# A change to a kernel

A Trainium2 kernel in raw Bass. Each change is traced through the code before it is run; then its result is given, and at the end why.

## The kernel

This version passes the check below. Parts that the changes do not touch are left out, as marked.

~~~python
from contextlib import ExitStack
import math
import numpy as np
import concourse.bass as bass
from concourse import mybir
ALU = mybir.AluOpType
ACT = mybir.ActivationFunctionType
AX = mybir.AxisListType
F32 = mybir.dt.float32
F16 = mybir.dt.float16
BF16 = mybir.dt.bfloat16
I32 = mybir.dt.int32
P = 128
# ... lines 14 to 16 left out
SCALE_FLOOR = 1e-5
# ... lines 18 to 23 stand in the diff
        self.rows = slice(0, 4) if half is None else slice(2 * half, 2 * half + 2)
        self.columns = slice(128 * self.rows.start, 128 * self.rows.stop)
        self.tiles = range(self.rows.start, self.rows.stop)
        self.last_part = 1 if half is None else half
        self.number = buffers * loop + offset
# ... lines 29 to 31 left out
        self.made = self.number + (1 if buffers == 1 else 0)
    def other(self, distance):
        return Batch(self.loop, self.offset + distance, self.buffers)
# ... lines 35 to 37 left out
def count(per_batch, batch, done):
# ... lines 39 to 80 stand in the diff
    ("z", 1, 0, 0, 0), ("qintT", 1, 1, 0, 0), ("z", 1, 1, 1, 0),
]
SCALAR_CLOSING = [
    ("x1T", 2, None, 0), ("load_res", 1, None, 0), ("x1T", 2, None, 1), ("round_x", 2, None, 0), ("round_x", 2, None, 1),
    ("round_x", 2, None, 2), ("round_x", 2, None, 3), ("qintT", 2, None, 0), ("x1T", 1, 0, 0), ("x1T", 1, 1, 1), ("round_x", 1, 0, 0),
# ... lines 86 to 92 stand in the diff
    ("x1_moments", 1, 0), ("z", 2, None, 1), ("x1_make", 1, 1), ("x1_stats", 1, 1), ("x1_moments", 1, 1), ("z_stats", 2, None),
# ... lines 94 to 105 left out
]
# ... lines 107 to 113 stand in the diff
            first = 0 if max(age[0:2]) <= max(age[1:3]) else 1
# ... lines 115 to 120 left out
BANK = bank_table()
def closing_banks():
    table = {}
    for stage, back, half, part, _ in TENSOR_CLOSING:
        key = stage, (half or 0) if stage == "qintT" else part, back
        if stage in PARTS and key not in table:
# ... lines 127 to 130 left out
def bank_of(stage, part, b):
# ... lines 132 to 137 stand in the diff
OFF_UNITS = (
# ... lines 139 to 143 left out
SPLITS = (("q", 0), ("k", 0), ("k", 1), ("q", 1))
# ... lines 145 to 161 left out
):
    B, S, D = x.shape
    LAT = W_down.shape[1]
    H = 16
    HD = D // H
    DC = D // P
    T = S // P
    HQ = H // 4
# ... lines 170 to 174 left out
    VDIM = HD + 1
# ... lines 176 to 178 left out
    with ExitStack() as ctx:
        def sb(name, shape, dt=F32):
            return ctx.enter_context(nc.sbuf_tensor(name, shape, dt))
        def sem(name):
            return ctx.enter_context(nc.semaphore(name))
        scores_ps = ctx.enter_context(nc.psum_tensor("scores_ps", [P, 4, S], F32))
        heads_ps = ctx.enter_context(nc.psum_tensor("heads_ps", [P, S], F32))
        misc_ps = ctx.enter_context(nc.psum_tensor("misc_ps", [P, 3, S], F32))
        def tokens(bank):
            return whole(bank).rearrange("p (t n) -> p t n", t=2)
# ... lines 189 to 195 left out
        def decay_of(tile):
            return decay[:, (T - 1 - tile) * P:(T - 1 - tile) * P + S]
# ... lines 198 to 209 stand in the diff
        edges = sb("edges", [P, 2, EDGE])
# ... lines 211 to 218 left out
        fast_ok = sb("fast_ok", [P, 1], I32)
# ... lines 220 to 227 stand in the diff
        q_rep = sb("q_rep", [P, PAIRS, 2, EDGE], F16)
        k_rep = sb("k_rep", [P, PAIRS, 2, EDGE], F16)
        v_sb = sb("v_sb", [P, 2, T, H * VDIM + W32 - VDIM])
        diagonal = sb("diagonal", [P, 2, 4, S])
        probs = sb("probs", [P, 2, 4, T, S])
        heads = sb("heads", [P, HQ, S])
        heads_c = sb("heads_c", [P, HQ // 2, S])
# ... lines 235 to 238 left out
        x1 = sb("x1", [P, 2, T, D])
# ... lines 240 to 259 left out
        den_dram = nc.dram_tensor("den_scratch", [2, 4, HQ, S], F32, kind="Internal").ap()
# ... lines 261 to 271 left out
        v_quad = probs[:, 0, 3].rearrange("p a n -> p (a n)")[:, 0:T * VQ].rearrange("p (t w) -> p t w", t=T)
# ... lines 273 to 278 stand in the diff
        wk = weight_in(x_res[:])
# ... lines 280 to 286 left out
        w_latT = out_sb[:].rearrange("p t n -> p (t n)")[0:LAT, DC * D:DC * D + D]
        squares = heads[:].rearrange("p a n -> p (a n)")[:, 0:3 * DC * D].rearrange("p (w c n) -> p w c n", w=3, c=DC)
        ones = ffn[:].rearrange("p t n -> p (t n)")[:, 0:P]
# ... lines 290 to 296 stand in the diff
        ws_half = xscale_inv[:, 0:DC]
        ws_neg_half = xscale_inv[:, DC:2 * DC]
        FIRST, SECOND, REST = 4, 7, 6
        first_loaded, second_loaded, rest_loaded, constants = map(sem, ("first_loaded", "second_loaded", "rest_loaded", "constants"))
        ffn_loaded = sem("ffn_loaded")
        setup_dve, setup_pe, setup_act = map(sem, ("setup_dve", "setup_pe", "setup_act"))
        x_loaded = sem("x_loaded")
        res_loaded, out_stored = sem("res_loaded"), sem("out_stored")
        ln_stats, ln_moments, ln_eps_added, ln_rstd, ln_ready = (
            {n: sem(f"ln{n}_{what}") for n in ln} for what in ("stats_done", "moments_done", "eps_added", "rstd_done", "ready"))
# ... lines 307 to 315 stand in the diff
            "z_var_scaled", "z_rstd", "z_shift", "square_ready", "ws_steps", "g_max_raw"))
        den_ready, heads_compacted = sem("den_ready"), sem("heads_compacted")
# ... lines 318 to 338 left out
        def run_pipeline(eng, iteration, enter_loop=None):
            def one(i):
                iteration(0, i, {group: 0 <= i + distance < B for group, distance in DISTANCE_OF.items()})
# ... lines 342 to 348 stand in the diff
                iteration(loop, 5, everything)
            for i in range(B - 2, B):
                one(i)
        def closing(back, half=None):
            return Batch(0, B - back, 2, half, back)
        @block.sync
# ... lines 355 to 361 stand in the diff
                (edges[:, FALL, :], c_decay[0:1, T * P:T * P + EDGE].to_broadcast([P, EDGE])),
# ... lines 363 to 382 left out
            def pack_den(b):
                sp.wait_ge(den_gathered, count(64, b, 64))
                packed = den_dram[0].rearrange("a g (s c) -> (a g s) c", s=8)
# ... lines 386 to 391 stand in the diff
# ... lines 392 to 429 left out
            def iteration(loop, offset, present):
# ... lines 431 to 438 stand in the diff
                store_k(b, 0)
# ... lines 440 to 464 left out
        def _(pe):
# ... lines 466 to 477 left out
            def xT_stage(b, part, piece):
# ... lines 479 to 482 left out
                ins.then_inc(in_psum["xT"], 1)
# ... lines 484 to 529 stand in the diff
                pe.wait_ge(x1n_ready, b.done)
                bank = claim("x1T", part, b)
# ... lines 532 to 591 left out
            def pv(b, quad, kt):
# ... lines 593 to 598 left out
                for g in range(4):
                    at = (4 * quad + g) * VDIM
                    ins = mm(heads_ps[W32 * g:W32 * (g + 1), :], v_sb[:, b.slot, kt, at:at + W32],
# ... lines 602 to 608 stand in the diff
                for h in range(STEPS):
                    if own:
                        if h == 0:
                            pe.wait_ge(rep_spread[0], 16 * SPREADS * (b.number + 1))
# ... lines 613 to 626 stand in the diff
# ... lines 627 to 648 left out
            def weight_norms():
                pe.wait_ge(setup_act, 1)
                for w in range(3):
# ... lines 652 to 657 stand in the diff
                pe.wait_ge(setup_dve, 3)
# ... lines 659 to 665 left out
            def opening_batch(b):
                turn_weights()
                latent_weights()
# ... lines 669 to 679 stand in the diff
# ... lines 680 to 686 left out
            def fast_path():
                run_pipeline(pe, iteration, enter_loop)
                for stage, back, half, part, piece in TENSOR_CLOSING:
# ... lines 690 to 702 stand in the diff
                        for g in range(4):
# ... lines 704 to 717 left out
                            for kt in range(T):
# ... lines 719 to 725 stand in the diff
        def _(act):
            def x1T_take(b, part):
                act.wait_ge(in_psum["x1T"], part_count("x1T", b, part))
                if b.half is not None:
# ... lines 730 to 735 stand in the diff
                nc.scalar.dma_start(x_in[:], x_tok[b.number]).then_inc(x_loaded, 16)
            def load_res(b, part):
# ... lines 738 to 740 left out
            def round_x(b, t):
# ... lines 742 to 745 left out
                ins = nc.scalar.activation(ffn[:, t, :], tokens(bank_of("xh", t // 2, b))[:, t % 2, :], ACT.Identity, bias=magic[:],
                                           scale=xscale_inv[:, t:t + 1])
                if t % 2:
                    ins.then_inc(taken["xh"], 1)
# ... lines 750 to 756 stand in the diff
# ... lines 757 to 763 left out
            def diag_exp(b, quad):
# ... lines 765 to 767 left out
                nc.scalar.activation(dst, src, ACT.Exp, scale=EXP_SCALE).then_inc(diag_probs, 1)
            def iteration(loop, offset, present):
# ... lines 770 to 778 stand in the diff
                        diag_exp(b, h // 8)
            def opening_batch(b):
# ... lines 781 to 790 stand in the diff
# ... lines 791 to 796 left out
            def general_path():
                with act.Fori(0, B) as i:
                    b = Batch(i, 0, 1)
                    act.wait_ge(out_stored, OPEN + 16 * b.number)
                    act.wait_ge(rep_spread[0], 16 * SPREADS)
# ... lines 802 to 808 stand in the diff
                                .then_inc(taken["q"], 1)
# ... lines 810 to 828 left out
        def _(pool):
# ... lines 830 to 877 left out
            def split(b, name, c):
                at = SPLITS.index((name, c))
                hl = q_hl if name == "q" else k_hl
                src = weighted[:, at % 2]
                pool.wait_ge(high_done, count(len(SPLITS), b, at + 1))
                nc.gpsimd.tensor_tensor(hl[:, c, 1], src, hl[:, c, 0], ALU.subtract).then_inc(split_done, 1)
# ... lines 884 to 887 left out
            def add_out(b):
# ... lines 889 to 897 left out
# ... lines 898 to 914 stand in the diff
                split(b, *SPLITS[3])
# ... lines 916 to 927 left out
        def _(dve):
# ... lines 929 to 952 left out
            def x_moments(b):
# ... lines 954 to 969 stand in the diff
                v.tensor_copy(y_sb[:, 2 * part:2 * part + 2, :], tokens(bank_of("y", part, b))).then_inc(taken["y"], 1)
            def heads_take(b, hq):
# ... lines 972 to 976 left out
            def weigh(b, name, part):
                at = SPLITS.index((name, part))
                dve.wait_ge(in_psum[name], part_count(name, b, part))
# ... lines 980 to 986 stand in the diff
                ins.then_inc(taken[name], 1)
                dve.wait_ge(taken[name], part_count(name, b, part))
                if not (isinstance(b.number, int) and b.number == 0):
                    dve.wait_ge(rep_spread[part], 16 * SPREADS * b.number)
                hl = q_hl if name == "q" else k_hl
                v.tensor_copy(hl[:, part, 0], weighted[:, at % 2]).then_inc(high_done, 1)
# ... lines 993 to 1017 left out
                    v.tensor_tensor(x1_hl[:, 1, :, b.columns], tokens(bank_of("x1T", part, b)), x1_hl[:, 0, :, b.columns], ALU.subtract)\
                        .then_inc(taken["x1T"], 1)
                    return
                v.tensor_tensor(x1_hl[:, 1, part, :], whole(bank_of("x1T", part, b)), x1_hl[:, 0, part, :], ALU.subtract)\
# ... lines 1022 to 1025 left out
                    ins = v.tensor_reduce(absmax[:, 2 * part:2 * part + 2], tokens(bank_of("xh", part, b)), AX.X, ALU.max,
                                          apply_absolute_value=True)
# ... lines 1028 to 1045 left out
                ln_stats_of(4, b, ffn[:])
# ... lines 1047 to 1054 stand in the diff
                quad, two = divmod(pair, 2)
# ... lines 1056 to 1061 left out
            def iteration(loop, offset, present):
                b = Batch(loop, offset, 2)
                own, post_a = present["own"], present["a"]
# ... lines 1065 to 1073 stand in the diff
                dve.wait_ge(ws_steps, 1)
# ... lines 1075 to 1105 left out
            def path_choice():
# ... lines 1107 to 1111 left out
                dve.wait_ge(ws_steps, 10)
# ... lines 1113 to 1119 stand in the diff
                v.tensor_copy(fast_ok[:], within_all).then_inc(setup_dve, 1)
            def opening_batch(b):
# ... lines 1122 to 1126 left out
                dve.wait_ge(setup_pe, 1)
# ... lines 1128 to 1135 stand in the diff
                weigh(b, "q", 0)
# ... lines 1137 to 1239 left out
~~~

## The check

Each version is built for the chip and then run in the instruction-level simulator with its race detector on. The run must end, and the outputs must be finite and agree with the reference within bounds. A version can fail by a data race, a semaphore race, a deadlock, NaN or inf, wrong values, a read of memory that it has not written, or a refusal by the build. The simulator fills memory that was never written with NaN and refuses most reads of bytes that still belong to an earlier tile. The race detector takes semaphore waits and drains, with what follows from them, as order. Queue order serves between TensorE's matmuls and transposes, except in the row-tile case below; on another engine it does not order a compute instruction's write after an earlier compute instruction's read, whatever the distance. It also counts as data races, when nothing orders them, two engines on one PSUM bank and 32-partition quadrant, reads included; two matmuls from different row tiles of one tiling mode into one bank and quadrant; and two Pool instructions in which different Q7 cores both read or both write the same 16 partitions, the cores being counted from each operand's start partition. A wait on an engine's compute instruction covers its earlier compute instructions. Most reads of SBUF or PSUM bytes last written under another tensor's name are refused, padding included.

## Change 1, to the kernel above

~~~diff
--- before.py
+++ after.py
@@ -18,6 +18,8 @@
 MAGIC = 1.5 * 2.0 ** 23
 K_GAIN = 16.0
 SCORE_BOUND, OPERAND_BOUND, VALUE_BOUND = 80.0, 512.0, 8.0
+W_GAIN = 2.0 ** 10
+WEIGHT_BOUND = 32.0
 class Batch:
     def __init__(self, loop, offset, buffers, half=None, back=None):
         self.loop, self.offset, self.buffers, self.half, self.back = loop, offset, buffers, half, back
@@ -39,42 +41,43 @@
     return per_batch * batch.number + done
 PARTS = {"xT": 2, "x1T": 2, "lat": 1, "xh": 2, "q": 2, "k": 2, "qintT": 1, "y": 2, "z": 2, "v": 2}
 DISTANCE_OF = {"load": 2, "pre": 1, "own": 0, "a": -1, "b": -2, "c": -3}
-GROUP = {
-    **dict.fromkeys(("load_x", "x_stats", "x_moments", "x_apply"), "load"),
-    **dict.fromkeys(("xT", "lat", "q", "k", "v", "q_split", "k_split"), "pre"),
-    **dict.fromkeys(("heads", "pv"), "own"),
-    **dict.fromkeys(("pv_end", "heads_end", "load_res", "den_invert", "heads_normalize", "y", "y_stats", "y_moments", "rstd2"), "a"),
-    **dict.fromkeys(("x1_make", "x1_stats", "x1_moments", "rstd3", "x1_apply", "x1T", "x1_low", "xh", "act_scales",
-                     "round_x", "quantize", "qintT"), "b"),
-    **dict.fromkeys(("z", "z_stats", "z_moments", "rstd4", "add_out"), "c"),
-}
-DISTANCE = {stage: DISTANCE_OF[group] for stage, group in GROUP.items()}
+PRE = ("xT", "lat", "q", "k", "v")
 STEPS = 32
 TENSOR_STEPS = {
-    1: [("z", 0, 0), ("z", 1, 0), ("pv_end", 3, 0)], 3: [("xT", 0, 0), ("pv_end", 3, 1)], 5: [("xT", 1, 0), ("pv_end", 3, 2)],
-    7: [("pv_end", 3, 3), ("lat", 0, 0)], 9: [("q", 0, 0), ("q", 0, 1)], 11: [("pv", 0, 0), ("x1T", 0, 0)],
-    13: [("x1T", 1, 0), ("pv", 0, 1)], 15: [("k", 0, 0), ("pv", 0, 2), ("k", 1, 0), ("pv", 0, 3)], 17: [("v", 0, 0), ("xh", 0, 0)],
-    19: [("xh", 1, 0), ("pv", 1, 0)], 21: [("pv", 1, 1), ("pv", 1, 2)], 23: [("q", 1, 0), ("q", 1, 1), ("pv", 1, 3)],
-    25: [("y", 0, 0), ("y", 0, 1)], 27: [("pv", 2, 0), ("qintT", 0, 0)], 29: [("y", 1, 0), ("y", 1, 1)],
-    31: [("pv", 2, 1), ("pv", 2, 2), ("pv", 2, 3)],
+    1: [("z", 0, 0, "c"), ("z", 1, 0, "c"), ("pv", 3, 0, "a")], 3: [("xT", 0, 0, "pre"), ("pv", 3, 1, "a")],
+    5: [("xT", 1, 0, "pre"), ("pv", 3, 2, "a")], 7: [("pv", 3, 3, "a"), ("lat", 0, 0, "pre")], 9: [("q", 0, 0, "pre"), ("q", 0, 1, "pre")],
+    11: [("pv", 0, 0, "own"), ("x1T", 0, 0, "b")], 13: [("x1T", 1, 0, "b"), ("pv", 0, 1, "own")],
+    15: [("k", 0, 0, "pre"), ("pv", 0, 2, "own"), ("k", 1, 0, "pre"), ("pv", 0, 3, "own")], 17: [("v", 0, 0, "pre"), ("xh", 0, 0, "b")],
+    19: [("xh", 1, 0, "b"), ("pv", 1, 0, "own")], 21: [("pv", 1, 1, "own"), ("pv", 1, 2, "own")],
+    23: [("q", 1, 0, "pre"), ("q", 1, 1, "pre"), ("pv", 1, 3, "own")], 25: [("y", 0, 0, "a"), ("y", 0, 1, "a")],
+    27: [("pv", 2, 0, "own"), ("qintT", 0, 0, "b")], 29: [("y", 1, 0, "a"), ("y", 1, 1, "a")],
+    31: [("pv", 2, 1, "own"), ("pv", 2, 2, "own"), ("pv", 2, 3, "own")],
 }
 SCALAR_STEPS = {
-    4: [("load_res", 0)], 12: [("x1T", 0)], 14: [("x1T", 1)], 15: [("load_x", 0)], 21: [("round_x", 0)],
-    22: [("round_x", 1), ("round_x", 2), ("round_x", 3)], 30: [("qintT", 0)],
+    4: [("load_res", 0, "a"), ("xT", 0, "pre")], 6: [("xT", 1, "pre")], 9: [("lat", 0, "pre")], 12: [("x1T", 0, "b")], 14: [("x1T", 1, "b")],
+    15: [("load_x", 0, "load")], 21: [("round_x", 0, "b")], 22: [("round_x", 1, "b"), ("round_x", 2, "b"), ("round_x", 3, "b")],
+    30: [("qintT", 0, "b")],
 }
 VECTOR_STEPS = {
-    1: [("z", 0), ("z", 1), ("x1_make",)], 2: [("xT", 0)], 5: [("x1_stats",), ("xT", 1), ("x1_moments",), ("z_stats",)],
-    8: [("heads_end", 3)], 10: [("lat", 0), ("q_split", 0), ("z_moments",)],
-    15: [("x1_low", 0), ("x1_low", 1), ("k_split", 0), ("den_invert",), ("k_split", 1)], 17: [("v", 0)],
-    18: [("heads", 0), ("act_scales",)], 20: [("v", 1), ("x_stats",), ("x_moments",), ("q_split", 1)], 25: [("heads", 1)],
-    26: [("quantize",)], 27: [("y", 0)], 28: [("y", 1), ("y_stats",), ("y_moments",), ("heads", 2)],
+    1: [("z", 0, "c"), ("z", 1, "c"), ("x1_make", "b")], 2: [("xT", 0, "pre")],
+    5: [("x1_stats", "b"), ("xT", 1, "pre"), ("x1_moments", "b"), ("z_stats", "c")], 8: [("heads", 3, "a")],
+    10: [("lat", 0, "pre"), ("q", 0, "pre"), ("z_moments", "c")],
+    15: [("x1_low", 0, "b"), ("x1_low", 1, "b"), ("k", 0, "pre"), ("den_invert", "a"), ("k", 1, "pre")], 17: [("v", 0, "pre")],
+    18: [("heads", 0, "own"), ("act_scales", "b")], 20: [("v", 1, "pre"), ("x_stats", "load"), ("x_moments", "load"), ("q", 1, "pre")],
+    25: [("heads", 1, "own")], 26: [("quantize", "b")], 27: [("y", 0, "a")],
+    28: [("y", 1, "a"), ("y_stats", "a"), ("y_moments", "a"), ("heads", 2, "own")],
 }
-POOL_STEPS = ["x1_apply", ("q", 0), "rstd4", "add_out", ("k", 0), "heads_normalize", ("k", 1), "x_apply", ("q", 1), "rstd2"]
-SYNC_STEPS = [("own", "spread", 1), ("a", "gather_den"), ("a", "pack_den"), ("pre", "store_q", 0), ("a", "compact", 1),
-              ("a", "return_den"), ("a", "spread_den"), ("pre", "store_k", 0), ("pre", "spread", 0), ("own", "compact", 0),
-              ("pre", "store_q", 1), ("pre", "store_k", 1), ("c", "store_out")]
+POOL_STEPS = [
+    ("x1_apply", "b"), ("q", 0, "pre"), ("rstd4", "c"), ("add_out", "c"), ("k", 0, "pre"), ("heads_normalize", "a"), ("k", 1, "pre"),
+    ("x_apply", "load"), ("q", 1, "pre"), ("rstd2", "a"),
+]
+SYNC_STEPS = [
+    ("own", "spread", 1), ("a", "gather_den"), ("a", "pack_den"), ("pre", "store_q", 0), ("a", "compact", 1), ("a", "return_den"),
+    ("a", "spread_den"), ("pre", "store_k", 0), ("pre", "spread", 0), ("own", "compact", 0), ("pre", "store_q", 1), ("pre", "store_k", 1),
+    ("c", "store_out"),
+]
 TENSOR_CLOSING = [
-    ("z", 3, None, 0, 0), ("pv_end", 1, None, 3, 0), ("pv_end", 1, None, 3, 1), ("pv_end", 1, None, 3, 2), ("pv_end", 1, None, 3, 3),
+    ("z", 3, None, 0, 0), ("pv", 1, None, 3, 0), ("pv", 1, None, 3, 1), ("pv", 1, None, 3, 2), ("pv", 1, None, 3, 3),
     ("z", 3, None, 1, 0), ("x1T", 2, None, 0, 0), ("x1T", 2, None, 1, 0), ("xh", 2, None, 0, 0), ("xh", 2, None, 1, 0),
     ("y", 1, 0, 0, 0), ("y", 1, 0, 0, 1), ("y", 1, 1, 1, 0), ("y", 1, 1, 1, 1), ("qintT", 2, None, 0, 0), ("z", 2, None, 0, 0),
     ("z", 2, None, 1, 0), ("x1T", 1, 0, 0, 0), ("x1T", 1, 1, 1, 0), ("xh", 1, 0, 0, 0), ("xh", 1, 1, 1, 0), ("qintT", 1, 0, 0, 0),
@@ -86,7 +89,7 @@
     ("round_x", 1, 0, 1), ("round_x", 1, 1, 2), ("round_x", 1, 1, 3), ("qintT", 1, 0, 0), ("qintT", 1, 1, 0),
 ]
 VECTOR_CLOSING = [
-    ("z", 3, None, 0), ("heads_end", 1, None, 3), ("x1_make", 2, None), ("z", 3, None, 1), ("x1_stats", 2, None),
+    ("z", 3, None, 0), ("heads", 1, None, 3), ("x1_make", 2, None), ("z", 3, None, 1), ("x1_stats", 2, None),
     ("x1_moments", 2, None), ("z_stats", 3, None), ("den_invert", 1, None), ("z_moments", 3, None), ("x1_low", 2, None, 0),
     ("x1_low", 2, None, 1), ("act_scales", 2, None), ("quantize", 2, None), ("y", 1, None, 0), ("y_stats", 1, 0), ("y_moments", 1, 0),
     ("y", 1, None, 1), ("y_stats", 1, 1), ("x1_make", 1, 0), ("y_moments", 1, 1), ("z", 2, None, 0), ("x1_stats", 1, 0),
@@ -107,7 +110,7 @@
 ORDER_ALL = [step for h in sorted(TENSOR_STEPS) for step in TENSOR_STEPS[h] if step[0] in PARTS]
 def bank_table():
     table, age = {}, [0, 0, 0]
-    for n, (stage, part, _) in enumerate(ORDER_ALL, 1):
+    for n, (stage, part, _, _) in enumerate(ORDER_ALL, 1):
         if (stage, part) in table:
             continue
         if stage in ("k", "v"):
@@ -132,6 +135,7 @@
     return BANK[stage, part] if b.back is None else CLOSING_BANK[stage, part, b.back]
 GENERAL_ORDER = {when: [step for name in names for step in ORDER_ALL if step[0] == name]
                  for when, names in (("before", ("xT", "lat", "q", "k", "v")), ("after", ("y", "x1T", "xh", "qintT", "z")))}
+PRODUCTS = ((0, 0), (0, 1), (1, 0))
 RATE = 0.01 * 0.01
 RISE, FALL = 0, 1
 EDGE = 384
@@ -198,12 +202,11 @@
         def columns(ver, tile, tiles=1):
             at = (tile - ver) * P
             return ver, slice(at, at + tiles * P)
-        wq = sb("wq", [P, DC, D])
+        wq_hl = sb("wq_hl", [P, 2, DC, D], F16)
         wo = sb("wo", [P, DC, D])
-        w_down = sb("w_down", [P, DC, LAT])
-        w_lat = sb("w_lat", [P, DC, LAT])
-        w_up_k = sb("w_up_k", [P, D])
-        w_up_v = sb("w_up_v", [P, D])
+        w_lat_hl = sb("w_lat_hl", [P, 2, DC, LAT], F16)
+        w_up_k_hl = sb("w_up_k_hl", [P, 2, D], F16)
+        w_up_v_hl = sb("w_up_v_hl", [P, 2, D], F16)
         ident = sb("ident", [P, P])
         ident_bf = sb("ident_bf", [P, P], BF16)
         hadamard = sb("hadamard", [P, P], F16)
@@ -220,8 +223,8 @@
         x_in = sb("x_in", [P, T, D])
         x_res = sb("x_res", [P, T, D])
         xn = sb("xn", [P, T, D])
-        xT = sb("xT", [P, DC, S])
-        latT = sb("latT", [P, S // 2])
+        xT_hl = sb("xT_hl", [P, 2, DC, S], F16)
+        latT_hl = sb("latT_hl", [P, 2, S // 2], F16)
         weighted = sb("weighted", [P, 2, SPAN])
         q_hl = sb("q_hl", [P, DC, 2, SPAN], F16)
         k_hl = sb("k_hl", [P, DC, 2, SPAN], F16)
@@ -273,6 +276,19 @@
         decay = probs[:, 1, 0].rearrange("p a n -> p (a n)")[:, 0:S + (T - 1) * P]
         block_scratch = probs[:, 1, 1].rearrange("p a n -> p (a n)")[:, 0:T * P].rearrange("p (t n) -> p t n", t=T)
         fall_head = probs[:, 1, 2].rearrange("p a n -> p (a n)")[:, 0:P]
+        xT = xT_hl[:].rearrange("p h c n -> p (h c n)").bitcast(F32).rearrange("p (c n) -> p c n", c=DC)
+        latT = latT_hl[:].rearrange("p h n -> p (h n)").bitcast(F32)
+        kept = diagonal[:].rearrange("p b g n -> p (b g n)")
+        at = 0
+        wq = kept[:, at:at + DC * D].rearrange("p (c n) -> p c n", c=DC)
+        at += DC * D
+        w_lat, w_down = (kept[:, at + w * DC * LAT:at + (w + 1) * DC * LAT].rearrange("p (c n) -> p c n", c=DC) for w in range(2))
+        at += 2 * DC * LAT
+        w_up_k, w_up_v = (kept[:, at + w * D:at + (w + 1) * D] for w in range(2))
+        at += 2 * D
+        sq_up = kept[:, at:at + 2 * D].rearrange("p (w n) -> p w n", w=2)
+        at += 2 * D
+        sq_lat = kept[:, at:at + DC * LAT].rearrange("p (c n) -> p c n", c=DC)
         def weight_in(buffer, at=0):
             flat = buffer.rearrange("p t n -> p (t n)")
             return flat[:, at:at + DC * D].rearrange("p (c n) -> p c n", c=DC)
@@ -290,7 +306,7 @@
         ws_wide = ffn[:].rearrange("p t n -> p (t n)")[:, P:P + DC * P].rearrange("p (c n) -> p c n", c=DC)
         norms = den_packed[:, 0:2 * H].rearrange("p (w h) -> p w h", w=2)
         norm_products = den_inv[:, 0:H]
-        within = heads_c[:].rearrange("p a n -> p (a n)")[:, 0:H + 3 * D]
+        within = x1[:].rearrange("p b t n -> p (b t n)")[:, 0:H + 4 * D]
         within_all = absmax[:, 0:1]
         ws_col = xscale[:, 0:DC]
         ws_sum = xscale[:, DC:2 * DC]
@@ -307,9 +323,11 @@
         in_psum = {s: sem(f"{s}_in_psum") for s in PARTS}
         taken = {s: sem(f"{s}_taken") for s in PARTS}
         def part_count(stage, b, part):
-            return PARTS[stage] * (b.made if GROUP[stage] == "pre" else b.number) + part + 1
+            return PARTS[stage] * (b.made if stage in PRE else b.number) + part + 1
         xn_ready, high_done, split_done, x1_high, x1_ready, x1n_ready = map(sem, (
             "xn_ready", "high_done", "split_done", "x1_high", "x1_ready", "x1n_ready"))
+        x_high, lat_high, heads_normed, heads_high = map(sem, ("x_high", "lat_high", "heads_normed", "heads_high"))
+        w_high, wq_low, w_low, w_lat_made, w_squared, w_scaled = map(sem, ("w_high", "wq_low", "w_low", "w_lat_made", "w_squared", "w_scaled"))
         absmax_ready, xscale_ready, inv_ready, qint_ready, ffn_normed, out_ready = map(sem, (
             "absmax_ready", "xscale_ready", "inv_ready", "qint_ready", "ffn_normed", "out_ready"))
         z_var_scaled, z_rstd, z_shift, square_ready, ws_steps, g_max_raw = map(sem, (
@@ -342,7 +360,7 @@
             everything = dict.fromkeys(DISTANCE_OF, True)
             for i in range(4):
                 one(i)
-            with eng.Fori(0, (B - 6) // 2) as loop:
+            with nc.Fori(0, (B - 6) // 2, engines=[eng.engine], head_slot={eng.engine: 0}) as loop:
                 if enter_loop is not None:
                     enter_loop(loop, Batch(loop, 4, 2))
                 iteration(loop, 4, everything)
@@ -355,7 +373,7 @@
         def _(sp):
             first = [
                 (wk, Wk.rearrange("(c p) n -> p c n", p=P)), (wv, Wv.rearrange("(c p) n -> p c n", p=P)),
-                (ident[:], c_ident), (w_down[:], W_down.rearrange("(c p) n -> p c n", p=P)),
+                (ident[:], c_ident), (w_down, W_down.rearrange("(c p) n -> p c n", p=P)),
             ]
             second = [
                 (edges[:, RISE, :], c_decay[P - 1:P, 0:EDGE].to_broadcast([P, EDGE])),
@@ -386,6 +404,8 @@
                 sp.dma_start(den_packed[:], packed).then_inc(den_ready, 16)
             def compact(b, half, heads_done, opened=0):
                 sp.wait_ge(heads_done, opened + count(HQ, b, 2 * (half + 1)))
+                if half == 0 and b.buffers == 2 and not (isinstance(b.number, int) and b.number == 0):
+                    sp.wait_ge(in_psum["y"], part_count("y", b.other(-1), 1))
                 for g in range(4):
                     row = 64 * half + HD * g
                     sp.dma_start(heads_c[row:row + HD], heads[W32 * g:W32 * g + HD, 2 * half:2 * half + 2, :])\
@@ -431,8 +451,6 @@
                 b = Batch(loop, offset, 2)
                 for group, step, *part in SYNC_STEPS:
                     if present[group]:
-                        if step == "compact" and part[0] == 0 and present["a"]:
-                            sp.wait_ge(in_psum["y"], part_count("y", b.other(-1), 1))
                         steps[step](b.other(DISTANCE_OF[group]), *part)
             def opening_batch(b):
                 store_q(b, 0)
@@ -484,46 +502,70 @@
             def lat_stage(b, part, piece):
                 bank = claim("lat", part, b)
                 pe.wait_ge(taken["xT"], part_count("xT", b, 1))
-                for c in range(DC):
-                    for half in range(2):
-                        ins = mm(misc_ps[LAT * half:LAT * (half + 1), bank, 0:S // 2], w_lat[:, c, :],
-                                 xT[:, c, half * S // 2:(half + 1) * S // 2], start=(c == 0), stop=(c == DC - 1))
+                if b.buffers == 1:
+                    for c in range(DC):
+                        for half in range(2):
+                            ins = mm(misc_ps[LAT * half:LAT * (half + 1), bank, 0:S // 2], w_lat[:, c, :],
+                                     xT[:, c, half * S // 2:(half + 1) * S // 2], start=(c == 0), stop=(c == DC - 1))
+                else:
+                    for c in range(DC):
+                        for n, (wh, xh) in enumerate(PRODUCTS):
+                            for half in range(2):
+                                ins = mm(misc_ps[LAT * half:LAT * (half + 1), bank, 0:S // 2], w_lat_hl[:, wh, c, :],
+                                         xT_hl[:, xh, c, half * S // 2:(half + 1) * S // 2], start=(c == 0 and n == 0),
+                                         stop=(c == DC - 1 and n == len(PRODUCTS) - 1))
                 ins.then_inc(in_psum["lat"], 1)
             def q_stage(b, part, piece):
                 if piece == 0:
                     claim("q", part, b)
                     pe.wait_ge(taken["xT"], part_count("xT", b, 1))
-                ins = mm(misc_ps[:, BANK["q", part], :], wq[:, piece, part * P:(part + 1) * P], xT[:, piece, :],
-                         start=(piece == 0), stop=(piece == DC - 1))
+                if b.buffers == 1:
+                    ins = mm(misc_ps[:, BANK["q", part], :], wq[:, piece, part * P:(part + 1) * P], xT[:, piece, :],
+                             start=(piece == 0), stop=(piece == DC - 1))
+                else:
+                    for n, (wh, xh) in enumerate(PRODUCTS):
+                        ins = mm(misc_ps[:, BANK["q", part], :], wq_hl[:, wh, piece, part * P:(part + 1) * P], xT_hl[:, xh, piece, :],
+                                 start=(piece == 0 and n == 0), stop=(piece == DC - 1 and n == len(PRODUCTS) - 1))
                 if piece == DC - 1:
                     ins.then_inc(in_psum["q"], 1)
             def k_stage(b, part, piece):
                 bank = claim("k", part, b)
                 claim("k", part, b, bank + 1)
                 pe.wait_ge(taken["lat"], part_count("lat", b, 0))
-                for half in range(2):
-                    rows = slice(LAT * half, LAT * (half + 1))
-                    ins = mm(misc_ps[:, bank + half, (1 - half) * S // 2:(2 - half) * S // 2], w_up_k[rows, part * P:(part + 1) * P],
-                             latT[rows, :], start=True, stop=True)
+                for n, (wh, lh) in enumerate(PRODUCTS if b.buffers == 2 else PRODUCTS[:1]):
+                    for half in range(2):
+                        rows = slice(LAT * half, LAT * (half + 1))
+                        out_k = misc_ps[:, bank + half, (1 - half) * S // 2:(2 - half) * S // 2]
+                        if b.buffers == 1:
+                            ins = mm(out_k, w_up_k[rows, part * P:(part + 1) * P], latT[rows, :], start=True, stop=True)
+                        else:
+                            ins = mm(out_k, w_up_k_hl[rows, wh, part * P:(part + 1) * P], latT_hl[rows, lh, :],
+                                     start=(n == 0), stop=(n == len(PRODUCTS) - 1))
                 ins.then_inc(in_psum["k"], 1)
             def v_stage(b, part, piece):
                 bank = claim("v", 0, b)
                 claim("v", 1, b, bank + 1)
                 pe.wait_ge(taken["lat"], part_count("lat", b, 0))
                 for n in range(2):
-                    for half in range(2):
-                        rows = slice(LAT * half, LAT * (half + 1))
-                        ins = mm(tokens(bank + half)[:, n, :], latT[rows, n * P:(n + 1) * P], w_up_v[rows, :], start=True, stop=True)
-                        if n == 1:
-                            ins.then_inc(in_psum["v"], 1)
+                    for m, (lh, wh) in enumerate(PRODUCTS if b.buffers == 2 else PRODUCTS[:1]):
+                        last = b.buffers == 1 or m == len(PRODUCTS) - 1
+                        for half in range(2):
+                            rows = slice(LAT * half, LAT * (half + 1))
+                            out_v = tokens(bank + half)[:, n, :]
+                            if b.buffers == 1:
+                                ins = mm(out_v, latT[rows, n * P:(n + 1) * P], w_up_v[rows, :], start=True, stop=True)
+                            else:
+                                ins = mm(out_v, latT_hl[rows, lh, n * P:(n + 1) * P], w_up_v_hl[rows, wh, :], start=(m == 0), stop=last)
+                            if n == 1 and last:
+                                ins.then_inc(in_psum["v"], 1)
             def y_stage(b, part, piece):
                 if piece == 0:
                     pe.wait_ge(heads_ready, b.done)
                     claim("y", part, b)
                 t = 2 * part + piece
+                out_y = tokens(bank_of("y", part, b))[:, piece, :]
                 for c in range(DC):
-                    ins = mm(tokens(bank_of("y", part, b))[:, piece, :], heads_c[:, c, t * P:(t + 1) * P], wo[:, c, :],
-                             start=(c == 0), stop=(c == DC - 1))
+                    ins = mm(out_y, heads_c[:, c, t * P:(t + 1) * P], wo[:, c, :], start=(c == 0), stop=(c == DC - 1))
                 if piece == 1:
                     ins.then_inc(in_psum["y"], 1)
             def x1T_stage(b, part, piece):
@@ -602,7 +644,7 @@
                              probs[:, quad % 2, g, kt, :], start=(kt == 0), stop=(kt == T - 1))
                 ins.then_inc(pv_done, 1)
             stages = {"xT": xT_stage, "lat": lat_stage, "q": q_stage, "k": k_stage, "v": v_stage, "y": y_stage,
-                      "x1T": x1T_stage, "xh": xh_stage, "qintT": qintT_stage, "z": z_stage, "pv": pv, "pv_end": pv}
+                      "x1T": x1T_stage, "xh": xh_stage, "qintT": qintT_stage, "z": z_stage, "pv": pv}
             def iteration(loop, offset, present):
                 b = Batch(loop, offset, 2)
                 own, post_a = present["own"], present["a"]
@@ -613,14 +655,14 @@
                         if h == STEPS // 2:
                             pe.wait_ge(rep_spread[1], 16 * SPREADS * (b.number + 1))
                         scores(b, h, not post_a)
-                    for stage, part, piece in TENSOR_STEPS.get(h, []):
-                        if present[GROUP[stage]]:
-                            stages[stage](b.other(DISTANCE[stage]), part, piece)
+                    for stage, part, piece, group in TENSOR_STEPS.get(h, []):
+                        if present[group]:
+                            stages[stage](b.other(DISTANCE_OF[group]), part, piece)
             def enter_loop(loop, b):
                 for held in holder[:3]:
                     await_taken(*held)
-                for stage, part, _ in ORDER_ALL:
-                    before = b.other(DISTANCE[stage] - 1)
+                for stage, part, _, group in ORDER_ALL:
+                    before = b.other(DISTANCE_OF[group] - 1)
                     holder[BANK[stage, part]] = (stage, part, before)
                     if stage == "k":
                         holder[BANK[stage, part] + 1] = (stage, part, before)
@@ -652,6 +694,11 @@
                     for ci in range(DC):
                         ins = mm(scores_ps[:, 2 + w // 2, (w % 2) * D:(w % 2 + 1) * D], ones, squares[:, w, ci, :],
                                  start=(ci == 0), stop=(ci == DC - 1))
+                pe.wait_ge(w_squared, 1)
+                mm(scores_ps[:, 3, D:2 * D], ones, sq_up[:, 0, :], start=True, stop=False)
+                for ci in range(DC):
+                    mm(scores_ps[:, 3, D:D + LAT], ones, sq_lat[:, ci, :], start=False, stop=False)
+                ins = mm(scores_ps[:, 3, D:2 * D], ones, sq_up[:, 1, :], start=False, stop=True)
                 ins.then_inc(setup_pe, 1)
             def turn_ternary():
                 pe.wait_ge(rest_loaded, 16 * REST)
@@ -669,11 +716,13 @@
                 for part in range(2):
                     xT_stage(b, part, 0)
                 pe.wait_ge(second_loaded, 16 * SECOND)
+                pe.wait_ge(wq_low, 1)
                 for piece in range(2):
                     q_stage(b, 0, piece)
                 pe.wait_ge(setup_dve, 4)
                 lat_stage(b, 0, 0)
                 turn_ternary()
+                pe.wait_ge(w_low, 1)
                 k_stage(b, 0, 0)
                 up_weights(0, w_up_k)
                 up_weights(1, w_up_v)
@@ -690,13 +739,13 @@
                     stages[stage](closing(back, half), part, piece)
             def general_path():
                 for stage, parts in PARTS.items():
-                    if GROUP[stage] == "pre":
+                    if stage in PRE:
                         pe.wait_ge(taken[stage], parts)
                 with pe.Fori(0, B) as i:
                     b = Batch(i, 0, 1)
                     pe.wait_ge(taken["z"], OPEN + 2 * b.number)
                     holder[:] = [None] * CLOSING_BANKS
-                    for stage, part, piece in GENERAL_ORDER["before"]:
+                    for stage, part, piece, _ in GENERAL_ORDER["before"]:
                         stages[stage](b, part, piece)
                     with pe.Fori(0, HQ) as a:
                         quad = HQ * i + a
@@ -719,7 +768,7 @@
                                 ins = mm(heads_ps[W32 * g:W32 * (g + 1), :], v_quad[:, kt, VDIM * g:VDIM * g + W32],
                                          probsT[:, kt, :], start=(kt == 0), stop=(kt == T - 1))
                             ins.then_inc(g_pv, 1)
-                    for stage, part, piece in GENERAL_ORDER["after"]:
+                    for stage, part, piece, _ in GENERAL_ORDER["after"]:
                         stages[stage](b, part, piece)
             both_paths(pe, fast_path, general_path)
         @block.scalar
@@ -730,6 +779,12 @@
                     nc.scalar.activation(x1_hl[:, 0, :, b.columns], tokens(bank_of("x1T", part, b)), ACT.Copy).then_inc(x1_high, 1)
                     return
                 nc.scalar.activation(x1_hl[:, 0, part, :], whole(bank_of("x1T", part, b)), ACT.Copy).then_inc(x1_high, 1)
+            def x_high_take(b, part):
+                act.wait_ge(in_psum["xT"], part_count("xT", b, part))
+                nc.scalar.activation(xT_hl[:, 0, part, :], misc_ps[:, BANK["xT", part], :], ACT.Copy).then_inc(x_high, 1)
+            def lat_high_take(b, part):
+                act.wait_ge(in_psum["lat"], part_count("lat", b, 0))
+                nc.scalar.activation(latT_hl[:, 0, :], misc_ps[:, BANK["lat", part], 0:S // 2], ACT.Copy).then_inc(lat_high, 1)
             def load_x(b, part):
                 if not (isinstance(b.number, int) and b.number == 0):
                     act.wait_ge(xn_ready, b.number)
@@ -750,7 +805,8 @@
             def qintT_take(b, part):
                 act.wait_ge(in_psum["qintT"], part_count("qintT", b, b.half or 0))
                 nc.scalar.activation(q_intT[:, :, b.columns], turned_bf16(bank_of("qintT", b.half or 0, b))[:, :, b.columns], ACT.Copy).then_inc(taken["qintT"], 1)
-            takes = {"round_x": round_x, "qintT": qintT_take, "x1T": x1T_take, "load_x": load_x, "load_res": load_res}
+            takes = {"round_x": round_x, "qintT": qintT_take, "x1T": x1T_take, "load_x": load_x, "load_res": load_res,
+                     "xT": x_high_take, "lat": lat_high_take}
             def off_exp(b, h, first):
                 pair, unit = divmod(h, 4)
                 quad, two = divmod(pair, 2)
@@ -770,9 +826,9 @@
                 b = Batch(loop, offset, 2)
                 own, post_a = present["own"], present["a"]
                 for h in range(STEPS):
-                    for stage, part in SCALAR_STEPS.get(h, []):
-                        if present[GROUP[stage]]:
-                            takes[stage](b.other(DISTANCE[stage]), part)
+                    for stage, part, group in SCALAR_STEPS.get(h, []):
+                        if present[group]:
+                            takes[stage](b.other(DISTANCE_OF[group]), part)
                     if own and h % 4:
                         off_exp(b, h, not post_a)
                     if own and h % 8 == 7:
@@ -781,10 +837,18 @@
                 load_x(b, 0)
                 act.wait_ge(x_loaded, 16)
                 nc.scalar.dma_start(wf, ffn_weight.rearrange("(c p) n -> p c n", p=P)).then_inc(ffn_loaded, 16)
-                nc.scalar.dma_start(wq[:], Wq.rearrange("(c p) n -> p c n", p=P)).then_inc(second_loaded, 16)
+                nc.scalar.dma_start(wq, Wq.rearrange("(c p) n -> p c n", p=P)).then_inc(second_loaded, 16)
                 act.wait_ge(second_loaded, 16 * SECOND)
-                nc.scalar.activation(squares[:, 0], wq[:], ACT.Square)
+                nc.scalar.activation(wq_hl[:, 0], wq, ACT.Copy, scale=W_GAIN).then_inc(w_high, 1)
+                for up, up_hl in ((w_up_k, w_up_k_hl), (w_up_v, w_up_v_hl)):
+                    nc.scalar.activation(up_hl[:, 0, :], up, ACT.Copy, scale=W_GAIN).then_inc(w_high, 1)
                 load_x(b.other(1), 0)
+                for part in range(2):
+                    x_high_take(b, part)
+                nc.scalar.activation(squares[:, 0], wq, ACT.Square)
+                lat_high_take(b, 0)
+                act.wait_ge(w_lat_made, 2)
+                nc.scalar.activation(sq_lat, w_lat, ACT.Square, scale=16.0)
                 for w in range(2):
                     act.wait_ge(setup_pe, 4 + w)
                     ins = nc.scalar.activation(squares[:, 1 + w].rearrange("p c n -> p (c n)"), scores_ps[:, 2 + w, :], ACT.Square)
@@ -802,7 +866,7 @@
                     act.wait_ge(xn_ready, b.loads)
                     nc.scalar.dma_start(x_in[:], x_tok[b.number]).then_inc(x_loaded, 16)
                     nc.scalar.dma_start(x_res[:], x_tok[b.number]).then_inc(res_loaded, 16)
-                    for stage, part, piece in GENERAL_ORDER["before"]:
+                    for stage, part, piece, _ in GENERAL_ORDER["before"]:
                         if piece == 0 and stage == "q":
                             act.wait_ge(in_psum["q"], part_count("q", b, part))
                             nc.scalar.activation(q_full[:, part, :], misc_ps[:, BANK["q", part], :], ACT.Copy, scale=1.0 / 16)\
@@ -898,17 +962,26 @@
                 pool.wait_ge(ffn_normed, b.done)
                 nc.gpsimd.tensor_tensor(out_sb[:, b.rows], out_sb[:, b.rows], x1[:, b.slot, b.rows], ALU.add).then_inc(out_ready, 1)
             steps = {"rstd2": lambda b: rstd(2, b), "rstd4": lambda b: rstd(4, b), "heads_normalize": heads_normalize, "add_out": add_out,
-                     "x_apply": x_apply, "x1_apply": x1_apply}
+                     "q": lambda b, c: split(b, "q", c), "k": lambda b, c: split(b, "k", c), "x_apply": x_apply, "x1_apply": x1_apply}
             def iteration(loop, offset, present):
                 b = Batch(loop, offset, 2)
                 for step in POOL_STEPS:
-                    if isinstance(step, tuple):
-                        if present["pre"]:
-                            split(b.other(1), *step)
-                    elif present[GROUP[step]]:
-                        steps[step](b.other(DISTANCE[step]))
+                    name, *part, group = step
+                    if present[group]:
+                        steps[name](b.other(DISTANCE_OF[group]), *part)
             def opening_batch(b):
                 x_apply(b)
+                pool.wait_ge(second_loaded, 16 * SECOND)
+                for w, up in enumerate((w_up_k, w_up_v)):
+                    nc.gpsimd.tensor_scalar(sq_up[:, w, :], up, W_GAIN, 0.0, ALU.mult, ALU.add).then_inc(w_scaled, 1)
+                pool.wait_ge(w_scaled, 2)
+                pool.wait_ge(w_high, 3)
+                for w, up_hl in enumerate((w_up_k_hl, w_up_v_hl)):
+                    nc.gpsimd.tensor_tensor(up_hl[:, 1, :], sq_up[:, w, :], up_hl[:, 0, :], ALU.subtract).then_inc(w_low, 1)
+                pool.wait_ge(w_low, 2)
+                for w, up in enumerate((w_up_k, w_up_v)):
+                    ins = nc.gpsimd.tensor_tensor(sq_up[:, w, :], up, up, ALU.mult)
+                ins.then_inc(w_squared, 1)
                 for name, c in SPLITS[:3]:
                     split(b, name, c)
                 x_apply(b.other(1))
@@ -954,16 +1027,29 @@
                 ln_moments_of(1, b)
             def xT_take(b, part):
                 dve.wait_ge(in_psum["xT"], part_count("xT", b, part))
-                v.tensor_copy(xT[:, part, :], misc_ps[:, BANK["xT", part], :]).then_inc(taken["xT"], 1)
+                bank = misc_ps[:, BANK["xT", part], :]
+                if b.buffers == 1:
+                    v.tensor_copy(xT[:, part, :], bank).then_inc(taken["xT"], 1)
+                    return
+                dve.wait_ge(x_high, part_count("xT", b, part))
+                v.tensor_tensor(xT_hl[:, 1, part, :], bank, xT_hl[:, 0, part, :], ALU.subtract).then_inc(taken["xT"], 1)
             def lat_take(b, part):
                 dve.wait_ge(in_psum["lat"], part_count("lat", b, 0))
-                v.tensor_copy(latT[:], misc_ps[:, BANK["lat", part], 0:S // 2]).then_inc(taken["lat"], 1)
+                bank = misc_ps[:, BANK["lat", part], 0:S // 2]
+                if b.buffers == 1:
+                    v.tensor_copy(latT, bank).then_inc(taken["lat"], 1)
+                    return
+                dve.wait_ge(lat_high, part_count("lat", b, 0))
+                v.tensor_tensor(latT_hl[:, 1, :], bank, latT_hl[:, 0, :], ALU.subtract).then_inc(taken["lat"], 1)
             def v_take(b, part):
                 dve.wait_ge(in_psum["v"], part_count("v", b, part))
                 for n in range(2):
                     dst = v_sb[:, b.slot, 2 * part + n, 0:H * VDIM].rearrange("p (h w) -> p h w", w=VDIM)[:, :, 0:HD]
                     src = tokens(BANK["v", 0] + part)[:, n, :].rearrange("p (h d) -> p h d", d=HD)
-                    ins = v.tensor_copy(dst, src)
+                    if b.buffers == 1:
+                        ins = v.tensor_copy(dst, src)
+                    else:
+                        ins = v.tensor_scalar(dst, src, 1.0 / W_GAIN ** 2, None, ALU.mult)
                 ins.then_inc(taken["v"], 1)
             def y_take(b, part):
                 dve.wait_ge(in_psum["y"], part_count("y", b, part))
@@ -980,7 +1066,7 @@
                 if not (isinstance(b.number, int) and b.number == 0 and at < 2):
                     dve.wait_ge(split_done, count(len(SPLITS), b, at - 1))
                 bank = misc_ps[:, BANK["q", part], :] if name == "q" else k_tokens(part)
-                gain = 16.0 * K_GAIN * (K_GAIN if name == "k" else 1.0)
+                gain = 16.0 * K_GAIN * (K_GAIN / W_GAIN ** 2 if name == "k" else 1.0 / W_GAIN)
                 for ver in range(2):
                     ins = v.scalar_tensor_tensor(weighted[:, at % 2, ver * EDGE:(ver + 1) * EDGE], bank[:, ver * P:ver * P + EDGE], gain,
                                                  edges[:, ver, :], ALU.mult, ALU.mult)
@@ -1047,8 +1133,8 @@
             def z_moments(b):
                 ln_moments_of(4, b)
             steps = {"x_stats": x_stats, "x_moments": x_moments, "xT": xT_take, "lat": lat_take, "v": v_take, "y": y_take,
-                     "q_split": lambda b, part: weigh(b, "q", part), "k_split": lambda b, part: weigh(b, "k", part),
-                     "heads": heads_take, "heads_end": heads_take, "den_invert": den_invert,
+                     "q": lambda b, part: weigh(b, "q", part), "k": lambda b, part: weigh(b, "k", part),
+                     "heads": heads_take, "den_invert": den_invert,
                      "y_stats": y_stats, "y_moments": y_moments, "x1_make": x1_make, "x1_stats": x1_stats, "x1_moments": x1_moments, "z": z_take,
                      "x1_low": x1_low, "act_scales": act_scales, "quantize": quantize, "z_stats": z_stats, "z_moments": z_moments}
             def weigh_diagonal(b, pair, first):
@@ -1065,9 +1151,9 @@
                 for h in range(STEPS):
                     if own and h % 4 == 0:
                         weigh_diagonal(b, h // 4, not post_a)
-                    for step, *part in VECTOR_STEPS.get(h, []):
-                        if present[GROUP[step]]:
-                            steps[step](b.other(DISTANCE[step]), *part)
+                    for step, *part, group in VECTOR_STEPS.get(h, []):
+                        if present[group]:
+                            steps[step](b.other(DISTANCE_OF[group]), *part)
             def ternary_weights():
                 dve.wait_ge(ffn_loaded, 16)
                 v.tensor_reduce(ws_sum, wf, AX.X, ALU.add, apply_absolute_value=True).then_inc(ws_steps, 1)
@@ -1113,7 +1199,8 @@
                 v.tensor_scalar(within[:, 0:H], norm_products, (SCORE_BOUND * 16 / R2) ** 2, None, ALU.is_le)
                 v.tensor_scalar(within[:, H:H + D], scores_ps[:, 2, 0:D], OPERAND_BOUND ** 2 / R2, None, ALU.is_le)
                 v.tensor_scalar(within[:, H + D:H + 2 * D], scores_ps[:, 2, D:2 * D], (OPERAND_BOUND / K_GAIN) ** 2 / R2, None, ALU.is_le)
-                v.tensor_scalar(within[:, H + 2 * D:H + 3 * D], scores_ps[:, 3, 0:D], VALUE_BOUND ** 2 / R2, None, ALU.is_le).then_inc(ws_steps, 1)
+                v.tensor_scalar(within[:, H + 2 * D:H + 3 * D], scores_ps[:, 3, 0:D], VALUE_BOUND ** 2 / R2, None, ALU.is_le)
+                v.tensor_scalar(within[:, H + 3 * D:H + 4 * D], scores_ps[:, 3, D:2 * D], WEIGHT_BOUND ** 2, None, ALU.is_le).then_inc(ws_steps, 1)
                 dve.wait_ge(ws_steps, 11)
                 v.tensor_reduce(within_all, within, AX.X, ALU.min).then_inc(ws_steps, 1)
                 dve.wait_ge(ws_steps, 12)
@@ -1128,8 +1215,14 @@
                 v.tensor_copy(wkvT, scores_ps[:, 2:4, 0:D]).then_inc(setup_dve, 1)
                 ternary_weights()
                 dve.wait_ge(setup_pe, 2)
-                v.tensor_copy(w_lat[:], scores_ps[:, 0, 0:DC * LAT].rearrange("p (c n) -> p c n", c=DC))
-                v.tensor_copy(w_latT, scores_ps[0:LAT, 1, 0:D]).then_inc(setup_dve, 1)
+                made = scores_ps[:, 0, 0:DC * LAT].rearrange("p (c n) -> p c n", c=DC)
+                v.tensor_scalar(w_lat_hl[:, 0], made, W_GAIN, None, ALU.mult).then_inc(w_lat_made, 1)
+                v.tensor_copy(w_latT, scores_ps[0:LAT, 1, 0:D])
+                v.tensor_copy(w_lat, made).then_inc(w_lat_made, 1)
+                dve.wait_ge(w_lat_made, 2)
+                v.scalar_tensor_tensor(w_lat_hl[:, 1], made, W_GAIN, w_lat_hl[:, 0], ALU.mult, ALU.subtract).then_inc(setup_dve, 1)
+                dve.wait_ge(w_high, 1)
+                v.scalar_tensor_tensor(wq_hl[:, 1], wq, W_GAIN, wq_hl[:, 0], ALU.mult, ALU.subtract).then_inc(wq_low, 1)
                 for part in range(2):
                     xT_take(b, part)
                 diagonal_tables()
~~~

### Trace

1. The hunks in order.
- Constants: adds W_GAIN = 1024 and WEIGHT_BOUND = 32.
- Step tables: GROUP and DISTANCE become a group entry in each step. `pv_end`, `heads_end`, `q_split` and `k_split` are renamed. Scalar gains xT at steps 4 and 6, and lat at 9.
- `bank_table`: unpacks four fields. PRODUCTS is added.
- SBUF: wq, w_down, w_lat and w_up_* become views of `diagonal`, next to new sq_up and sq_lat. New tensors are wq_hl, w_lat_hl, w_up_k_hl, w_up_v_hl, xT_hl and latT_hl.
- `within` moves from heads_c to x1 and grows by D.
- New semaphores: x_high, lat_high, w_high, wq_low, w_low, w_lat_made, w_squared, w_scaled, and the unused heads_normed and heads_high.
- Loop: `eng.Fori` becomes `nc.Fori(..., engines=..., head_slot=...)`.
- Sync: the y wait moves into `compact`.
- TensorE: lat, q, k and v use three fp16 products; weight_norms gains four matmuls in scores bank 3.
- ScalarE, Pool and VectorE: produce the high and low halves; gains change.

2. Layout of `kept`. With S=512, D=256, DC=2 and LAT=64, `diagonal` holds 2*4*512 = 4096 floats. The offsets are wq 0..511, w_lat and w_down 512..767, w_up_* 768..1279, sq_up 1280..1791, sq_lat 1792..1919. No two overlap, and each generator is unpacked before `at` moves. SBUF falls: 5 KiB of fp32 weights leave, 4.5 KiB of fp16 arrive, and xT and latT keep their size. `within` needs 16+4*256 = 1040 floats. The old 1024 of heads_c would not do; 2048 of x1 do.

3. Tables. PE order under the new TENSOR_STEPS is the old one entry by entry (z, z, pv; xT, pv; ... q, q at 23), so BANK is unchanged. `pv` is not in PARTS and so stays out of ORDER_ALL. Pool and Sync orders match too. The moved wait in `compact` applies for half 0 and number not 0, which is where `present["a"]` held before. `heads` for quad 3 runs with group "a", as `heads_end` did.

4. Steady state of xT_hl. ACT waits `in_psum["xT"]`, writes the high half and increments x_high. DVE waits x_high, subtracts and increments `taken["xT"]`. ACT and DVE read one PSUM bank, but x_high orders them, and the bank is released only by DVE. Could ACT overwrite while PE still reads the previous batch? PE's last reader is q(1,1) at step 23; the xT matmul at step 3 of the next iteration follows it on PE, and the wait on it covers earlier PE work. DVE's old read is covered since PE waited `taken["xT"]` before lat. Counts: two x_high per batch, batch 0 giving 1 and 2, batch 1 giving 3 and 4, equal to `part_count`.

5. Steady state of latT_hl. ACT at step 9 waits lat, which PE issues at step 7 after the previous k and v. DVE at step 10 waits lat_high. One increment per batch matches.

6. Does the new ACT to DVE dependency close a cycle? DVE step 2 waits ACT step 4. ACT needs exps 1 to 3, hence PE scores 1 to 3; PE step 3 needs nothing from DVE beyond step 1, z being taken there. DVE step 5 needs ACT step 6: exp 5 needs PE scores 5, whose exp 3 is done. DVE step 10 needs ACT step 9, which passes `diag_exp` at 7, needing DVE's weigh at h=4. All point backwards. `load_res` stands ahead of xT at ACT step 4. Its wait is left out; x_res feeds the residual add that `x1_make` presumably performs at DVE step 1. The printed lines give no cycle.

7. Opening, weights.
- `second_loaded` is waited by ACT and Pool before they read the w_up views. ACT makes wq_hl high (w_high 1), then the w_up highs (2, 3).
- DVE waits w_high 1, writes wq low and increments wq_low, which PE waits for before q.
- Pool waits w_scaled 2 and w_high 3, subtracts, waits w_low 2, then overwrites sq_up with squares. Its write after read is thus ordered. Start partitions are alike, so each Q7 core keeps its own rows.
- w_lat_hl high is followed by a wait on w_lat_made 2 before DVE reads it back. The setup_dve increment sits on the last of these, so PE's wait still covers them and the PSUM reads.

8. PE waits only `w_low, 1` before k. Is the low half of w_up_v_hl, made at w_low 2, ordered before v? v claims two adjacent banks of three, and k part 1 held two adjacent banks of three, so they share one. v therefore waits for k part 1 to be taken unless another holder has since taken that bank, and such a holder would itself have waited. That taking is `weigh(k,1)`, at = 2, whose wait is split_done >= 1. Pool's first split follows both w_low increments in Pool's stream. The chain closes the suspicion, and the high half follows through `pool.wait_ge(w_high, 3)`.

9. Opening progress. ACT's `x_high_take` needs PE xT, which needs Pool's `x_apply(b)`, placed before Pool's new waits. `lat_high_take` needs PE lat, after q; q needs wq_low and taken xT, both before any DVE wait on lat. ACT then waits w_lat_made 2, already done by DVE. `setup_pe, 4 + w` comes from up_weights after k part 0, and k needs taken lat, hence lat_high, already issued. No cycle.

10. weight_norms. The first new matmul has start=True on bank 3 columns D:2D. It clears the bank's bits, but the group in columns 0:D is finished and its data stay, as the Trainium skill's PSUM page states. The sq_lat matmuls hit columns with bits set and add, and so does the last. sq_up is covered by w_squared. sq_lat is covered by setup_act, since ACT writes it before the squares that increment it.

11. Reuse of `diagonal` and x1. The first `weigh_diagonal` write comes after path_choice. By then DVE has waited on weight_norms, which stands behind setup_act, w_squared and PE's own reads of w_up. DVE's own read of wq is covered through wq_low and PE. `within` is reduced and waited at ws_steps 12 before x1 is written by batches. Whether the left-out general views use `diagonal` is not shown.

12. Matmul structure. In k and v the two row tiles write banks `bank` and `bank + 1`, never one bank. In v, n=1 starts only after n=0 is finished in that bank. In lat the halves are different quadrants. Each DVE subtract has at most one PSUM input; fp16 outputs are in SBUF.

13. Values. The high and low parts recover about 22 bits. q carries 1024 and `weigh` divides by W_GAIN; k and v carry 1024^2 and divide by W_GAIN ** 2. Range: the check bounds |w_up| below 32, so 32768 fits fp16. Column norms of w_lat are below 2 and the norm of xn is about 16, so lat times 1024 stays near 32768. General keeps fp32 without W_GAIN for xT, lat, q, k and v: `b.buffers == 1` selects it in the lat, q, k and v stages and in DVE's xT, lat and v takes.

14. Weighing. No printed line gives a fault. The riskiest new access is PE's read of w_up_v_hl's low half, which `w_low, 1` does not cover; the split_done wait in `weigh` closes it. What stays open is the `nc.Fori` form and the left-out aliases and `load_res` wait. The forecast is a pass.

Verdict before the run: it passes the check (chance of passing: 77 in 100).

### Result

The version passed the check. It also gave the right result on a Trainium2 chip.

## Why change 1 passed

A near version deadlocked:

~~~text
DeadlockException: Deadlock detected!
simulate(): machine quiescent with 18 timeline(s) still parked — deadlock:
  core 0 I-4131: parked on SemWait { wait: SyncWait { sync_type: semaphore, id: 156, ant_name: Some("x1n_ready"), wait_mode: sem_ge_imm, wait_value: Some(31), wait_reg: None }, receive_overhead_ns: 12 }
  core 0 I-5370: parked on SemWait { wait: SyncWait { sync_type: semaphore, id: 132, ant_name: Some("x1T_in_psum"), wait_mode: sem_ge_imm, wait_value: Some(61), wait_reg: None }, receive_overhead_ns: 8 }
[cut]
~~~

From that version to this one (the hunks that bear on the fault; one other is left out):

~~~diff
--- before.py
+++ after.py
@@ -45,32 +45,36 @@
 STEPS = 32
 TENSOR_STEPS = {
-    1: [("z", 0, 0, "c"), ("z", 1, 0, "c"), ("xT", 0, 0, "pre"), ("xT", 1, 0, "pre")], 3: [("pv", 3, 0, "a"), ("pv", 3, 1, "a")],
-    5: [("y", 0, 0, "b"), ("y", 0, 1, "b"), ("lat", 0, 0, "pre")], 7: [("pv", 3, 2, "a"), ("pv", 3, 3, "a")],
-    9: [("q", 0, 0, "pre"), ("q", 0, 1, "pre"), ("y", 1, 0, "b"), ("y", 1, 1, "b")], 11: [("pv", 0, 0, "own"), ("pv", 0, 1, "own")],
-    13: [("k", 0, 0, "pre"), ("q", 1, 0, "pre"), ("q", 1, 1, "pre")],
-    15: [("pv", 0, 2, "own"), ("pv", 0, 3, "own")], 17: [("k", 1, 0, "pre"), ("v", 0, 0, "pre")],
-    19: [("pv", 1, 0, "own"), ("pv", 1, 1, "own")], 21: [("x1T", 0, 0, "b"), ("x1T", 1, 0, "b")], 23: [("pv", 1, 2, "own"), ("pv", 1, 3, "own")],
-    25: [("xh", 0, 0, "b"), ("xh", 1, 0, "b")], 27: [("pv", 2, 0, "own"), ("pv", 2, 1, "own")], 29: [("qintT", 0, 0, "b")],
-    31: [("pv", 2, 2, "own"), ("pv", 2, 3, "own")],
+    1: [("z", 0, 0, "c"), ("z", 1, 0, "c"), ("pv", 3, 0, "a")], 3: [("xT", 0, 0, "pre"), ("pv", 3, 1, "a")],
+    5: [("xT", 1, 0, "pre"), ("pv", 3, 2, "a")], 7: [("pv", 3, 3, "a"), ("lat", 0, 0, "pre")], 9: [("q", 0, 0, "pre"), ("q", 0, 1, "pre")],
+    11: [("pv", 0, 0, "own"), ("x1T", 0, 0, "b")], 13: [("x1T", 1, 0, "b"), ("pv", 0, 1, "own")],
+    15: [("k", 0, 0, "pre"), ("pv", 0, 2, "own"), ("k", 1, 0, "pre"), ("pv", 0, 3, "own")], 17: [("v", 0, 0, "pre"), ("xh", 0, 0, "b")],
+    19: [("xh", 1, 0, "b"), ("pv", 1, 0, "own")], 21: [("pv", 1, 1, "own"), ("pv", 1, 2, "own")],
+    23: [("q", 1, 0, "pre"), ("q", 1, 1, "pre"), ("pv", 1, 3, "own")], 25: [("y", 0, 0, "a"), ("y", 0, 1, "a")],
+    27: [("pv", 2, 0, "own"), ("qintT", 0, 0, "b")], 29: [("y", 1, 0, "a"), ("y", 1, 1, "a")],
+    31: [("pv", 2, 1, "own"), ("pv", 2, 2, "own"), ("pv", 2, 3, "own")],
 }
 SCALAR_STEPS = {
-    2: [("xT", 0, "pre"), ("xT", 1, "pre")], 6: [("lat", 0, "pre")],
-    15: [("load_x", 0, "load")], 20: [("load_res", 0, "a")], 22: [("x1T", 0, "b"), ("x1T", 1, "b")], 26: [("round_x", 0, "b"), ("round_x", 1, "b")],
-    27: [("round_x", 2, "b"), ("round_x", 3, "b")], 30: [("qintT", 0, "b")],
+    4: [("load_res", 0, "a"), ("xT", 0, "pre")], 6: [("xT", 1, "pre")], 9: [("lat", 0, "pre")], 12: [("x1T", 0, "b")], 14: [("x1T", 1, "b")],
+    15: [("load_x", 0, "load")], 21: [("round_x", 0, "b")], 22: [("round_x", 1, "b"), ("round_x", 2, "b"), ("round_x", 3, "b")],
+    30: [("qintT", 0, "b")],
 }
 VECTOR_STEPS = {
-    1: [("z", 0, "c"), ("z", 1, "c")], 2: [("xT", 0, "pre"), ("xT", 1, "pre")], 5: [("z_stats", "c"), ("z_moments", "c")],
-    6: [("y", 0, "b"), ("lat", 0, "pre")], 8: [("heads", 3, "a"), ("q", 0, "pre")],
-    10: [("y", 1, "b"), ("y_stats", "b"), ("y_moments", "b")], 12: [("k", 0, "pre"), ("q", 1, "pre")],
-    14: [("x1_make", "b"), ("den_invert", "a"), ("x1_stats", "b"), ("x1_moments", "b")], 16: [("heads", 0, "own"), ("k", 1, "pre")],
-    18: [("v", 0, "pre"), ("v", 1, "pre")], 20: [("x_stats", "load"), ("x_moments", "load")],
-    22: [("x1_low", 0, "b"), ("x1_low", 1, "b")], 24: [("heads", 1, "own")], 26: [("act_scales", "b")],
-    28: [("quantize", "b")], 31: [("heads", 2, "own")],
+    1: [("z", 0, "c"), ("z", 1, "c"), ("x1_make", "b")], 2: [("xT", 0, "pre")],
+    5: [("x1_stats", "b"), ("xT", 1, "pre"), ("x1_moments", "b"), ("z_stats", "c")], 8: [("heads", 3, "a")],
+    10: [("lat", 0, "pre"), ("q", 0, "pre"), ("z_moments", "c")],
+    15: [("x1_low", 0, "b"), ("x1_low", 1, "b"), ("k", 0, "pre"), ("den_invert", "a"), ("k", 1, "pre")], 17: [("v", 0, "pre")],
+    18: [("heads", 0, "own"), ("act_scales", "b")], 20: [("v", 1, "pre"), ("x_stats", "load"), ("x_moments", "load"), ("q", 1, "pre")],
+    25: [("heads", 1, "own")], 26: [("quantize", "b")], 27: [("y", 0, "a")],
+    28: [("y", 1, "a"), ("y_stats", "a"), ("y_moments", "a"), ("heads", 2, "own")],
 }
-POOL_STEPS = [("rstd4", "c"), ("q", 0, "pre"), ("rstd2", "b"), ("k", 0, "pre"), ("q", 1, "pre"), ("x1_apply", "b"), ("k", 1, "pre"),
-              ("add_out", "c"), ("heads_normalize", "a"), ("x_apply", "load")]
-SYNC_STEPS = [("own", "spread", 1), ("a", "gather_den"), ("a", "pack_den"), ("pre", "store_q", 0), ("a", "compact", 1),
-              ("a", "return_den"), ("pre", "store_k", 0), ("a", "spread_den"), ("pre", "spread", 0), ("own", "compact", 0),
-              ("pre", "store_q", 1), ("pre", "store_k", 1), ("c", "store_out")]
+POOL_STEPS = [
+    ("x1_apply", "b"), ("q", 0, "pre"), ("rstd4", "c"), ("add_out", "c"), ("k", 0, "pre"), ("heads_normalize", "a"), ("k", 1, "pre"),
+    ("x_apply", "load"), ("q", 1, "pre"), ("rstd2", "a"),
+]
+SYNC_STEPS = [
+    ("own", "spread", 1), ("a", "gather_den"), ("a", "pack_den"), ("pre", "store_q", 0), ("a", "compact", 1), ("a", "return_den"),
+    ("a", "spread_den"), ("pre", "store_k", 0), ("pre", "spread", 0), ("own", "compact", 0), ("pre", "store_q", 1), ("pre", "store_k", 1),
+    ("c", "store_out"),
+]
 TENSOR_CLOSING = [
     ("z", 3, None, 0, 0), ("pv", 1, None, 3, 0), ("pv", 1, None, 3, 1), ("pv", 1, None, 3, 2), ("pv", 1, None, 3, 3),
~~~

The most breakable place is the seam between the step tables and the closing tables. The deciding rule comes from the code: opening, iterations and closing together must run each stage once for each batch, or once for each part, piece or half it is split into. `DISTANCE_OF` puts "a" at -1 and "b" at -2, so the last iteration, own B-1, runs "a" for B-2 but "b" only for B-3. The closing lists supply "y" with back 1 only, and "x1T" with backs 2 and 1. Entries such as `25: [("y", 0, 0, "a"), ("y", 0, 1, "a")]`, the "a" on `y_stats` and `y_moments`, and `("rstd2", "a")` therefore keep batch B-2 complete.

The near version moved y, its statistics and rstd2 to "b", while the printed hunk alters no closing entry. Batch B-2 then gets no y at all. Its x1 cannot be finished, so `x1_apply` never makes it ready. The message fits: `x1n_ready` 31 is `b.done` for batch 30 (taking `done`, whose line is left out, as the number plus one), and `x1T_in_psum` 61 is 2*30+0+1, the same batch. The waits are likely PE's x1T with back 2 and ScalarE's `("x1T", 2, None, 0)`; the message names neither engine. B is not printed, and 30 is B-2 if B is 32. Pool's closing lines and the body of `x1_make` are also left out, so the middle of that chain is inferred.

The trace in hindsight. The forecast was right. Step 3 came nearest to deciding it, keeping every stage's distance as before, but it compared only the steady tables and never asked whether the closing lists supply what the last iteration leaves undone. Step 6 found the ScalarE to VectorE order acyclic but guessed at the `load_res` wait and at `x1_make`; step 8 assumed the left-out opening order of k part 1 and v. Step 13 bounded lat and the up weights but not the fp16 range of `wq_hl`. The pass settles in the simulator the open doubts on the `nc.Fori` form and the `load_res` wait; the chip run also gave the right result.

To carry over. When a change retags pipeline stages with a batch distance, list for each of the last batches which stages the iterations run and which the closing tables run, and check that every stage on every engine occurs exactly once for each part, piece or half it is split into.
